# A change to a kernel

A Trainium2 kernel in raw Bass. Each change is traced through the code before it is run; then its result is given, and at the end why.

## The inputs

From the reference program:

~~~python
kernel_name = 'mk_macaron_d1_jaxref_r8_0481f6'
_drawn_inputs = setup_inputs
def setup_inputs(seed: int=0):
    np.random.seed(seed)
    _w = jnp.asarray
    def _L0_attn_setup():
        import jax, jax.numpy as jnp
        import numpy as np
        key = jax.random.key(seed)
        ks = jax.random.split(key, 6)
        B_, S, D, N = (8, 512, 128, 16)
        return {'x': jax.random.normal(ks[0], (B_, S, D), dtype=jnp.float32), 'A': jax.random.normal(ks[1], (N, N), dtype=jnp.float32), 'B': jax.random.normal(ks[2], (D, N), dtype=jnp.float32), 'C': jax.random.normal(ks[3], (N, D), dtype=jnp.float32), 'W_out': jax.random.normal(ks[4], (D, D), dtype=jnp.float32) * 0.02, 'b_out': jax.random.normal(ks[5], (D,), dtype=jnp.float32) * 0.02}
    _L0_attn_in = _L0_attn_setup()
    def _L0_ffn_setup():
        import jax, jax.numpy as jnp
        import numpy as np
        D_IN, D_HID = (128, 512)
        def _ternary(key, shape):
            return jax.random.randint(key, shape, -1, 2).astype(jnp.float32)
        def _tlin(x, w, s):
            return jnp.einsum('bsi,oi->bso', x, w) * s
        key = jax.random.key(seed)
        ks = jax.random.split(key, 12)
        inv = lambda fan: 1.0 / np.sqrt(fan).astype(np.float32)
        return {'x': jax.random.normal(ks[0], (4, 256, D_IN), dtype=jnp.float32), 'w1_w': _ternary(ks[1], (D_HID, D_IN)), 'w1_s': jax.random.uniform(ks[2], (D_HID,), dtype=jnp.float32) * inv(D_IN), 'w2_w': _ternary(ks[3], (D_HID, D_IN)), 'w2_s': jax.random.uniform(ks[4], (D_HID,), dtype=jnp.float32) * inv(D_IN), 'h1_w': _ternary(ks[5], (D_HID, D_HID)), 'h1_s': jax.random.uniform(ks[6], (D_HID,), dtype=jnp.float32) * inv(D_HID), 'h2_w': _ternary(ks[7], (D_HID, D_HID)), 'h2_s': jax.random.uniform(ks[8], (D_HID,), dtype=jnp.float32) * inv(D_HID), 'w3_w': _ternary(ks[9], (D_IN, D_HID)), 'w3_s': jax.random.uniform(ks[10], (D_IN,), dtype=jnp.float32) * inv(D_HID)}
    _L0_ffn_in = _L0_ffn_setup()
    _d = {'L0_attn_x': _L0_attn_in['x'], 'L0_attn_A': _L0_attn_in['A'], 'L0_attn_B': _L0_attn_in['B'], 'L0_attn_C': _L0_attn_in['C'], 'L0_attn_W_out': _L0_attn_in['W_out'], 'L0_attn_b_out': _L0_attn_in['b_out'], 'L0_ffn_w1_w': _L0_ffn_in['w1_w'], 'L0_ffn_w1_s': _L0_ffn_in['w1_s'], 'L0_ffn_w2_w': _L0_ffn_in['w2_w'], 'L0_ffn_w2_s': _L0_ffn_in['w2_s'], 'L0_ffn_h1_w': _L0_ffn_in['h1_w'], 'L0_ffn_h1_s': _L0_ffn_in['h1_s'], 'L0_ffn_h2_w': _L0_ffn_in['h2_w'], 'L0_ffn_h2_s': _L0_ffn_in['h2_s'], 'L0_ffn_w3_w': _L0_ffn_in['w3_w'], 'L0_ffn_w3_s': _L0_ffn_in['w3_s']}
    _x0 = _d['L0_attn_x']
    _d['L0_attn_x'] = jax.random.normal(jax.random.fold_in(jax.random.key(seed), 1), (8, 512, 128), dtype=_x0.dtype)
    del _x0
    return _d
def setup_inputs(seed=0):
    import zlib
    import numpy as np
    out = dict(_drawn_inputs(seed))
    spreads = {}
    factors = {}
    for name, (base, spread) in spreads.items():
        noise = np.random.default_rng([zlib.crc32(name.encode()), seed]).standard_normal(out[name].shape)
        drawn = base * np.exp(spread * noise) if base else spread * noise
        out[name] = jnp.asarray(drawn.astype(out[name].dtype))
    for name, factor in factors.items():
        out[name] = (out[name] * factor).astype(out[name].dtype)
    return out
~~~

## The kernel

This version passes the check below. Parts that the changes do not touch are left out, as marked.

~~~python
from contextlib import ExitStack
import concourse.bass as bass
from concourse import mybir
F32 = mybir.dt.float32
F32R = mybir.dt.float32r
I32 = mybir.dt.int32
U16 = mybir.dt.uint16
ALU = mybir.AluOpType
ACT = mybir.ActivationFunctionType
P = 128
SEQS = 8
LENGTH = 512
STATES = 16
HALVES = 2
SEQH = SEQS // HALVES
BLOCKS = 8
ROUNDS = BLOCKS - 1
STEPS = LENGTH // BLOCKS
CHUNKS = 8
CSTEPS = STEPS // CHUNKS
SCOLS = SEQH * BLOCKS
HCOLS = CSTEPS * SCOLS
N = HALVES * HCOLS
FIRST = 3
SKIP = 1
FIRST_PASS = CHUNKS - FIRST - SKIP
HID = 512
# ... lines 28 to 39 stand in the diff
        def bank(name):
            return ctx.enter_context(nc.psum_tensor(name, [P, N], F32))
        def sem(name):
            return ctx.enter_context(nc.semaphore(name))
# ... lines 44 to 50 stand in the diff
        w_hi = sb("w_hi", [P, WOFF[5]], F32R)
        w_lo = sb("w_lo", [P, WOFF[5]], F32R)
        y1_hi = sb("y1_hi", [P, KT, N], F32R)
        y1_lo = sb("y1_lo", [P, KT, N], F32R)
        y2_hi = sb("y2_hi", [P, KT, N], F32R)
        y2_lo = sb("y2_lo", [P, KT, N], F32R)
        y3_hi = sb("y3_hi", [P, KT, N], F32R)
        y3_lo = sb("y3_lo", [P, KT, N], F32R)
        xn_hi = sb("xn_hi", [P, N], F32R)
        xn_lo = sb("xn_lo", [P, N], F32R)
        y1 = sb("y1", [P, KT, N])
        y23 = sb("y23", [P, KT, N])
        th = sb("th", [P, 2, N])
        u = sb("u", [P, 2, N])
        x_all = sb("x_all", [P, CHUNKS * N])
        x2_all = sb("x2_all", [P, CHUNKS * N])
        lnin = sb("lnin", [P, N])
        x1c = sb("x1c", [P, N])
        outb = sb("outb", [P, N])
        xnt_f = sb("xnt_f", [P, N])
        xnt_m = sb("xnt_m", [P, N])
        xn2 = sb("xn2", [P, N])
        xb_all = sb("xb_all", [P, CHUNKS * HCOLS])
        ne_cnt = sb("ne_cnt", [P, len(PIECES)])
# ... lines 75 to 80 left out
        mask = sb("mask", [P, 6])
        ones = sb("ones", [P, 1])
        a_raw = sb("a_raw", [P, P])
        a_mix = sb("a_mix", [P, P], F32R)
        b_rep = sb("b_rep", [P, 2 * STATES])
# ... lines 86 to 92 left out
        xt_all = x2_all
        st_f = sb("st_f", [P, QT, 6])
        st_m = sb("st_m", [P, QT, 6])
        mv_f = sb("mv_f", [P, QT, 2])
        mv_m = sb("mv_m", [P, QT, 2])
        ve_f = sb("ve_f", [P, QT])
        ve_m = sb("ve_m", [P, QT])
        rs_f = sb("rs_f", [P, QT])
        rs_m = sb("rs_m", [P, QT])
        nmean = sb("nmean", [P, QT])
        nbias = sb("nbias", [P, QT])
        spare = sb("spare", [P, 1])
        spare_act = sb("spare_act", [P, 1])
        mhalf = sb("mhalf", [P, QT])
        epsc = sb("epsc", [P, QT])
# ... lines 108 to 127 left out
        ld_w = [sem(f"ld_w{i}") for i in range(len(PIECES))]
# ... lines 129 to 131 left out
        ld_scan = sem("ld_scan")
        ld_x0 = [sem(f"ld_x0_{i}") for i in range(2)]
# ... lines 134 to 138 left out
        w_hi_ready = sem("w_hi_ready")
        w3_hi_ready = sem("w3_hi_ready")
        w_lo1_ready = sem("w_lo1_ready")
# ... lines 142 to 152 left out
        var = {k: sem(f"var_{k}") for k in "fm"}
        veps = {k: sem(f"veps_{k}") for k in "fm"}
        rstd = {k: sem(f"rstd_{k}") for k in "fm"}
        normed = {k: sem(f"normed_{k}") for k in "fm"}
        feat = {k: sem(f"feat_{k}") for k in "fm"}
        normed_first = sem("normed_first")
# ... lines 159 to 185 left out
        step_t = sem("step_t")
        step_h = sem("step_h")
        ends_r = sem("ends_r")
        h_ne_r = sem("h_ne_r")
        h_nes_r = sem("h_nes_r")
        agree_mm = sem("agree_mm")
        again_r = sem("again_r")
        att_mm = sem("att_mm")
        x2_r = sem("x2_r")
        x2_saved = sem("x2_saved")
        y3_hi_half = sem("y3_hi_half")
        y3_lo_half = sem("y3_lo_half")
        l4_mm_half = sem("l4_mm_half")
        l4_out_half = sem("l4_out_half")
        out_half = sem("out_half")
# ... lines 201 to 206 stand in the diff
        def cols(t, c, width=N):
            return t[:, bass.ds(c * width, width)]
        def l1_banks(g, m, late=False):
            if late:
                return B1_LATE[m]
            if isinstance(g, int) and g <= 1:
                return (B1_START if g == 0 else B1_NEXT)[m]
            return B1[m]
        def turned(g):
            return 0 if isinstance(g, int) and g <= 1 else g - 2
        def span(t):
            return slice(t * SCOLS, (t + 1) * SCOLS)
        def by_seq(t):
            return t.rearrange("p (s b) -> p s b", s=SEQH)
        def slot(c):
            return (c - FIRST) % CHUNKS if isinstance(c, int) else c - FIRST
        @block.tensor
        def _(pe):
            def split_mm(out, layer, k, m, hi, lo, first, last, gen, high=True):
                pairs = ([(w_hi, hi), (w_hi, lo)] if high else []) + ([(w_lo, hi), (w_lo, lo)] if gen else [])
                for i, (w, y) in enumerate(pairs):
                    mm = nc.tensor.matmul(out, wtile(w, layer, k, m), y, start=first and i == 0,
                                          stop=last and i == len(pairs) - 1)
                return mm
            def middle_tokens(mid, att):
                pe.wait_ge(l4_out, mid + 1)
                wait(pe, x2_r, att)
                for q in range(QT):
                    mm = nc.tensor.transpose(MI[:, q * P:(q + 1) * P], x1c[:, q * P:(q + 1) * P], ident[:, :])
                mm.then_inc(tok["m"], 1)
            def front_tokens(g):
# ... lines 238 to 241 left out
                for q in range(QT):
                    mm = nc.tensor.transpose(FR[:, q * P:(q + 1) * P], lnin[:, q * P:(q + 1) * P], ident[:, :])
                mm.then_inc(tok["f"], 1)
            def to_features(kind, src, bankt, g):
                pe.wait_ge(normed[kind], g + 1)
                if kind == "f" and not (isinstance(g, int) and g <= 1):
# ... lines 248 to 250 left out
                for q in range(QT):
                    mm = nc.tensor.transpose(bankt[:, q * P:(q + 1) * P], src[:, q * P:(q + 1) * P], ident[:, :])
                mm.then_inc(feat[kind], 1)
# ... lines 254 to 337 left out
            def last_layer4(g, r, gen):
                def part(half, ks):
                    cut = slice(half * HCOLS, (half + 1) * HCOLS)
                    for k in ks:
                        mm = split_mm(B4_LAST[half][:, cut], 4, k, 0, y3_hi[:, k, cut], y3_lo[:, k, cut], k == 0, k == KT - 1, gen)
                    return mm
                for k in range(KT - 1):
# ... lines 345 to 349 left out
                    part(0, [k])
                    part(1, [k])
                pe.wait_ge(y3_lo_half, r + 1)
                part(0, [KT - 1]).then_inc(l4_mm_half, 1)
                pe.wait_ge(y3_lo_dve, (KT - 1) * (g + 1))
                part(1, [KT - 1]).then_inc(l4_mm, 1)
            def x_times_b(c):
                pe.wait_ge(xn2_r, c + 1)
                wait(pe, step_h, (c - SKIP) * CSTEPS)
                for j in range(2 * HALVES):
                    half = j % HALVES
                    mm = nc.tensor.matmul(SC[j * 2 * STATES:(j + 1) * 2 * STATES, 0:HCOLS], b_rep[:, :],
                                          xn2[:, half * HCOLS:(half + 1) * HCOLS], start=True, stop=True)
# ... lines 363 to 375 left out
            def attention(gb, c):
                pe.wait_ge(step_h, (gb + FIRST_PASS + 1) * CSTEPS)
                wait(pe, x2_r, gb)
                for half in range(HALVES):
                    mm = nc.tensor.matmul(MI[:, half * HCOLS:(half + 1) * HCOLS], cw_mix[:, half, :], h[:, :],
                                          start=True, stop=True)
                mm.then_inc(att_mm, 1)
            def early_turn(g, gen, mid, scan):
# ... lines 384 to 408 left out
                step(5)
                layer1(g + 1, 2, gen)
                layer3(g, 1, gen)
                step(6)
                layer3(g, 2, gen)
                step(7)
                layer1(g + 1, 3, gen)
                layer3(g, 3, gen)
                if isinstance(mid, int) and mid == 0:
                    pe.wait_ge(ld_scan, 48)
                x_times_b(mid)
                to_features("f", xnt_f, FR, g + 2)
            def zeros(n):
                for _ in range(n):
                    nc.tensor.matmul(SC[:, :], y3_lo[:, 0, 0:P], y3_lo[:, 0, :], start=True, stop=True)
# ... lines 424 to 430 stand in the diff
                pe.wait_ge(w_lo1_ready, 1)
                for b in range(2):
                    nc.tensor.matmul(out[b][:, :], w[b][1], xn_hi[:, :], start=False, stop=False)
                pe.wait_ge(xn_lo_r, 1)
                for b in range(2):
                    nc.tensor.matmul(out[b][:, :], w[b][0], xn_lo[:, :], start=False, stop=False)
                    mm = nc.tensor.matmul(out[b][:, :], w[b][1], xn_lo[:, :], start=False, stop=True)
                mm.then_inc(l1_mm, 1)
            def first_layer2(k, ms=range(KT)):
                pe.wait_ge(y1_hi_r[k], 1)
                if k < KT - 1:
                    pe.wait_ge(y1_lo_r, k + 1)
                for m in ms:
                    if k == 0 and m == 2:
                        pe.wait_ge(y1_r, 3)
                    w = wtile(w_hi, 2, k, m)
# ... lines 447 to 449 left out
            def first_layer3(y, gen, *pairs):
                for k, m in pairs:
                    w = wtile(w_hi, 3, k, m)
# ... lines 453 to 455 left out
                    if gen:
                        mm = nc.tensor.matmul(B3_FIRST[m][:, :], wtile(w_lo, 3, k, m), y[:, k, :], start=False,
                                              stop=k == KT - 1 and low)
                return mm
            def first_turn(gen):
                pe.wait_ge(y1_lo_last, 1)
                if gen:
                    pe.wait_ge(w_lo_ready, 1)
                for m in range(KT):
                    if gen:
                        for k in range(KT):
                            w = wtile(w_lo, 2, k, m)
                            nc.tensor.matmul(B2[m][:, :], w, y1_hi[:, k, :], start=False, stop=False)
                            nc.tensor.matmul(B2[m][:, :], w, y1_lo[:, k, :], start=False, stop=False)
                    nc.tensor.matmul(B2[m][:, :], wtile(w_hi, 2, KT - 1, m), y1_lo[:, KT - 1, :], start=False,
# ... lines 471 to 477 stand in the diff
                pe.wait_ge(y2_hi_r, 2)
                first_layer3(y2_hi, gen, (0, 1), (1, 0), (1, 1))
                pe.wait_ge(y2_lo_pool, 1)
                first_layer3(y2_lo, gen, (0, 0), (0, 1))
                pe.wait_ge(y2_lo_dve, 1)
                first_layer3(y2_lo, gen, (1, 0), (1, 1))
                pe.wait_ge(y2_hi_r, 3)
                first_layer3(y2_hi, gen, (2, 0), (2, 1), (0, 2), (1, 2))
                pe.wait_ge(y2_hi_r, 4)
                first_layer3(y2_hi, gen, (3, 0))
                pe.wait_ge(y2_lo_pool, 2)
                first_layer3(y2_lo, gen, (2, 0), (0, 2))
                pe.wait_ge(y2_lo_dve, 2)
                first_layer3(y2_lo, gen, (3, 0)).then_inc(l3_mm, 1)
# ... lines 492 to 500 left out
                to_features("f", xnt_f, FR, 2)
            def middle_turn(g, gen, c):
# ... lines 503 to 520 left out
                if c > 0:
                    to_features("f", xnt_f, FR, g + 1)
# ... lines 523 to 548 left out
            def turn(k, g, gen, att, scan, joined=True):
# ... lines 550 to 565 left out
                to_features("f", xnt_f, FR, g + 1)
# ... lines 567 to 580 left out
            def round_(r, gen):
# ... lines 582 to 585 left out
                else:
# ... lines 587 to 593 left out
                    to_features("f", xnt_f, FR, gb + CHUNKS)
# ... lines 595 to 616 left out
            def more_rounds(gen):
                with pe.Fori(1, ROUNDS) as r:
                    round_(r, gen)
            more = pe.alloc_register("more")
            pe.wait_ge(zeros_set, 1)
            zeros(WARM)
            pe.wait_ge(ld_id, 16)
            for q in range(QT):
                if q < QT - 1:
                    pe.wait_ge(normed_first, q + 1)
                else:
                    pe.wait_ge(normed["f"], 1)
                bankt = FR if q < QT // 2 else F[1]
                mm = nc.tensor.transpose(bankt[:, q * P:(q + 1) * P], xnt_f[:, q * P:(q + 1) * P], ident[:, :])
                if q == QT // 2 - 1:
# ... lines 632 to 639 stand in the diff
            first_layer2(0)
            pe.wait_ge(ld_cw, 32)
            pe.wait_ge(u_r, 2)
            nc.tensor.matmul(SC[:, 0:P], ct[:, :], wout[:, :], start=True, stop=True).then_inc(cw_mm, 1)
# ... lines 644 to 649 stand in the diff
            pe.wait_ge(cw_ready, 2)
            nc.tensor.matmul(SC[0:1, 0:1], ne_sum[:, :], ones[:, :], start=True, stop=True).then_inc(gen_mm, 1)
            first_layer2(2, range(KT - 1, KT))
            first_layer2(3)
            pe.wait_ge(gen_ready, 1)
            is_general = pe.value_load(general[0:1, 0:1], min_val=0, max_val=1)
            pe.reg_mov(more, 1)
            with pe.If(is_general == 0):
                first_round(False)
            with pe.If_ne(more, 0):
                with pe.If(is_general == 0):
                    more_rounds(False)
                with pe.If(is_general != 0):
                    first_round(True)
                    with pe.If_ne(more, 0):
                        more_rounds(True)
        @block.vector
        def _(dve):
            def statistics(kind, g, tile, st, mv):
                for q in range(QT):
                    i = nc.vector.bn_stats(st[:, q, :], tile[:, q * P:(q + 1) * P])
                i.then_inc(bns[kind], 1)
                dve.wait_ge(bns[kind], g + 1)
                nc.vector.memset(spare[:, :], 0.0)
                for q in range(QT):
                    i = nc.vector.bn_aggr(mv[:, q, :], st[:, q, :])
                i.then_inc(var[kind], 1)
            def first_stats(g):
# ... lines 678 to 681 left out
                statistics("f", g, cols(xt_all, g), st_f, mv_f)
            def front_stats(g):
                dve.wait_ge(tok["f"], g + 1 - CHUNKS)
                statistics("f", g, FR, st_f, mv_f)
            def mean_negated(g):
                dve.wait_ge(var["f"], g + 1)
                wait(dve, nbias_r, turned(g))
                nc.vector.tensor_scalar(nmean[:, :], mv_f[:, :, 0], -1.0, None, ALU.mult).then_inc(nmean_r, 1)
# ... lines 690 to 692 left out
            def normalise(kind, g, bankt, mv, rs, out):
                dve.wait_ge(rstd[kind], g + 1)
                wait(dve, feat[kind], g)
                for q in range(QT):
                    i = nc.vector.tensor_scalar(out[:, q * P:(q + 1) * P], bankt[:, q * P:(q + 1) * P],
                                                mv[:, q, 0:1], rs[:, q:q + 1], ALU.subtract, ALU.mult)
                i.then_inc(normed[kind], 1)
            def xn_low(g):
                dve.wait_ge(xn_hi_r, g + 1)
                nc.vector.tensor_tensor(xn_lo[:, :], FR[:, :], xn_hi[:, :].bitcast(F32), ALU.subtract).then_inc(xn_lo_r, 1)
            def gate(g, m, late=False):
                dve.wait_ge(th_r, 4 * g + m + 1)
                wait(dve, y1_r, 4 * g + m - 1)
                nc.vector.scalar_tensor_tensor(out=u[:, m % 2, :], in0=th[:, m % 2, :], scalar=1.0,
                                               in1=l1_banks(g, m, late)[0][:, :],
                                               op0=ALU.add, op1=ALU.mult).then_inc(u_r, 1)
            def gated(g, m, late=False):
# ... lines 710 to 714 left out
                nc.vector.scalar_tensor_tensor(out=y1[:, m, :], in0=l1_banks(g, m, late)[1][:, :],
                                               scalar=s12h[:, m:m + 1], in1=u[:, m % 2, :],
                                               op0=ALU.mult, op1=ALU.mult).then_inc(y1_r, 1)
# ... lines 718 to 724 left out
            def low1(g):
                dve.wait_ge(y1_hi_r[KT - 1], g + 1)
                nc.vector.tensor_tensor(y1_lo[:, KT - 1, :], y1[:, KT - 1, :], y1_hi[:, KT - 1, :].bitcast(F32),
                                        ALU.subtract).then_inc(y1_lo_last, 1)
            def low(g, k, hi_r, y, y_hi, y_lo, out_sem):
                dve.wait_ge(hi_r, 4 * g + k + 1)
                nc.vector.tensor_tensor(y_lo[:, k, :], y[:, k, :], y_hi[:, k, :].bitcast(F32), ALU.subtract).then_inc(out_sem, 1)
            def layer4(phase, g, c):
                dve.wait_ge(l4_mm, g + 1)
                if phase == 0:
# ... lines 735 to 737 left out
                    res, dst = cols(x_all, c), x1c[:, :]
                else:
# ... lines 740 to 742 left out
                    res, dst = cols(x2_all, c), outb[:, :]
                nc.vector.scalar_tensor_tensor(out=dst, in0=B4[:, :], scalar=s3h[:, :], in1=res,
                                               op0=ALU.mult, op1=ALU.add).then_inc(l4_out, 1)
            def scan_low(n, t):
                dve.wait_ge(step_t, n * CSTEPS + t + 1)
                nc.vector.tensor_tensor(h[0:64, span(t)], SC[0:64, span(CSTEPS + t)], h[0:64, span(t)].bitcast(F32),
                                        ALU.subtract).then_inc(step_h, 1)
            def attention(gb, c):
# ... lines 751 to 754 left out
                nc.vector.scalar_tensor_tensor(out=lnin[:, :], in0=MI[:, :], scalar=sc[:, 4 * KT + 1:4 * KT + 2],
                                               in1=cols(x_all, slot(c)), op0=ALU.add, op1=ALU.add).then_inc(x2_r, 1)
# ... lines 757 to 760 left out
            def mix_parts(i):
                if i == 0:
                    dve.wait_ge(parts, 1)
                    dve.wait_ge(cw_ready, 2)
                    for i, raw in enumerate((a_raw, cw_rep)):
                        nc.vector.tensor_tensor(part_lo[:, i, :], raw[:, :], part_hi[:, i, :].bitcast(F32), ALU.subtract).then_inc(parts, 1)
                    return
                dve.wait_ge(ld_scan, 48)
                for i in range(3):
                    nc.vector.tensor_scalar(part_own[:, i, :], part_hi[:, min(i, 1), :].bitcast(F32), mask[:, 2 * i:2 * i + 1], None,
                                            ALU.mult).then_inc(parts, 1)
            def mix(i):
                dve.wait_ge(parts, 6)
                out = (a_mix[:, :], cw_mix[:, 0, :], cw_mix[:, 1, :])[i]
                nc.vector.scalar_tensor_tensor(out=out, in0=part_lo[:, min(i, 1), :], scalar=mask[:, 2 * i + 1:2 * i + 2],
                                               in1=part_own[:, i, :], op0=ALU.mult, op1=ALU.add).then_inc(mixed, 1)
# ... lines 777 to 828 left out
            def middle_turn(g, c):
# ... lines 830 to 852 left out
                else:
# ... lines 854 to 857 left out
                    normalise("f", g + 1, FR, mv_f, rs_f, xnt_f)
# ... lines 859 to 873 left out
            def turn(k, g, att, scan, joined=True):
# ... lines 875 to 885 left out
                normalise("f", g + 1, FR, mv_f, rs_f, xnt_f)
# ... lines 887 to 903 left out
            def last_results(g, r):
                low(g, 1, y3_hi_r, y23, y3_hi, y3_lo, y3_lo_dve)
                low(g, 2, y3_hi_r, y23, y3_hi, y3_lo, y3_lo_dve)
                last_low(slice(0, HCOLS), y3_hi_half, r + 1, y3_lo_half)
                last_low(slice(HCOLS, N), y3_hi_r, 4 * g + 4, y3_lo_dve)
# ... lines 909 to 914 left out
            def last_low(part, ready, value, out_sem):
                dve.wait_ge(ready, value)
                nc.vector.tensor_tensor(y3_lo[:, KT - 1, part], y23[:, KT - 1, part], y3_hi[:, KT - 1, part].bitcast(F32),
                                        ALU.subtract).then_inc(out_sem, 1)
            def last_layer4(half, out_sem):
                cut = slice(half * HCOLS, (half + 1) * HCOLS)
                nc.vector.scalar_tensor_tensor(out=outb[:, cut], in0=B4_LAST[half][:, cut], scalar=s3h[:, :],
                                               in1=cols(x2_all, CHUNKS - 1)[:, cut], op0=ALU.mult, op1=ALU.add).then_inc(out_sem, 1)
            def count(i):
                off, width = PIECES[i]
                dve.wait_ge(ld_w[i], 16)
                nc.vector.reduce_max(ne_cnt[:, i:i + 1], w_raw[:, off:off + width].bitcast(U16)[:, 0::2],
                                     axis=mybir.AxisListType.X).then_inc(ne_ready, 1)
            nc.vector.memset(y3_lo[:, 0, :].bitcast(F32), 0.0).then_inc(zeros_set, 1)
            nc.vector.memset(h[:, span(CSTEPS - 1)].bitcast(F32), 0.0)
            nc.vector.memset(h_first[:, :].bitcast(F32), 0.0)
            nc.vector.memset(ones[:, :], 1.0)
            nc.vector.memset(epsc[:, :], EPS)
            nc.vector.memset(mhalf[:, :], -0.5).then_inc(set_up, 1)
            for q in range(QT):
                if q % 2 == 0:
                    dve.wait_ge(ld_x0[q // 2], 16)
                i = nc.vector.bn_stats(st_f[:, q, :], cols(xt_all, 0)[:, q * P:(q + 1) * P])
            i.then_inc(bns["f"], 1)
            dve.wait_ge(bns["f"], 1)
            nc.vector.memset(spare[:, :], 0.0)
# ... lines 941 to 946 stand in the diff
            dve.wait_ge(set_up, 3)
# ... lines 948 to 964 stand in the diff
            layer1(0, 2)
            count(3)
            layer1(0, 3)
            xn_low(1)
            count(4)
            dve.wait_ge(ne_ready, COUNTED)
            dve.wait_ge(ne_act, len(PIECES) - COUNTED)
            nc.vector.reduce_sum(ne_sum[:, :], ne_cnt[:, :], axis=mybir.AxisListType.X).then_inc(ne_ready, 1)
            off, width = PIECES[-1]
            nc.vector.tensor_copy(w_hi[:, off:off + width], w_raw[:, off:off + width]).then_inc(w3_hi_ready, 1)
            dve.wait_ge(gen_mm, 1)
            nc.vector.tensor_scalar(general[:, :], SC[0:1, 0:1], 0.0, None, ALU.is_gt).then_inc(gen_ready, 1)
            first_stats(2)
            normalise("f", 2, cols(xt_all, 2), mv_f, rs_f, xnt_f)
# ... lines 979 to 989 left out
            nc.vector.tensor_tensor(y1_lo[:, 2, :], y1[:, 2, :], y1_hi[:, 2, :].bitcast(F32), ALU.subtract).then_inc(y1_lo_r, 1)
# ... lines 991 to 1001 left out
            def round_(r):
# ... lines 1003 to 1005 left out
                else:
# ... lines 1007 to 1012 left out
                    normalise("f", gb + CHUNKS, FR, mv_f, rs_f, xnt_f)
# ... lines 1014 to 1023 left out
                if isinstance(r, int):
# ... lines 1025 to 1029 left out
                    nc.vector.reduce_sum(h_nes[:, :], h_ne[:, :, :].rearrange("p s b -> p (s b)"),
                                         axis=mybir.AxisListType.X).then_inc(h_nes_r, 1)
# ... lines 1032 to 1048 left out
        def _(act):
# ... lines 1050 to 1088 left out
            def keep_xb(c):
                act.wait_ge(xb_mm, c + 1)
                place = (c + FIRST) % CHUNKS if isinstance(c, int) else c + FIRST
                nc.scalar.copy(cols(xb_all, place, HCOLS), SC[:, 0:HCOLS]).then_inc(sc_set, 1)
            def inject(n, c):
                act.wait_ge(step_h, n * CSTEPS)
                nc.scalar.copy(SC[:, 0:HCOLS], cols(xb_all, c, HCOLS)).then_inc(sc_set, 1)
            def normalise(g, between=lambda: None):
                act.wait_ge(nbias_r, turned(g) + 1)
                wait(act, feat["f"], g)
                for q in range(QT):
                    if q == QT // 2:
                        between()
                    i = nc.scalar.activation(xnt_f[:, q * P:(q + 1) * P], cols(xt_all, g)[:, q * P:(q + 1) * P],
                                             ACT.Identity, bias=nbias[:, q:q + 1], scale=rs_f[:, q:q + 1])
                i.then_inc(normed["f"], 1)
# ... lines 1105 to 1199 left out
            def last_turn(g, r):
                for m in range(KT):
                    gelu2(g, m)
                if isinstance(r, int):
                    act.wait_ge(again_r, 1)
                    act.reg_load(need, again[0:1, 0:1])
                for m in range(KT - 1):
                    gelu3(g, m, banks=B3_LAST)
                act.wait_ge(l3_mm, 4 * g + KT)
                act.wait_ge(y2_lo_dve, 2 * g + 2)
                wait(act, l4_mm, g)
                s = sc[:, 3 * KT + KT - 1:3 * KT + KT]
                for part, ready in ((slice(0, HCOLS), y3_hi_half), (slice(HCOLS, N), y3_hi_r)):
                    nc.scalar.activation(y23[:, KT - 1, part], B3_LAST[KT - 1][:, part], ACT.Gelu, scale=s)
                    nc.scalar.activation(y3_hi[:, KT - 1, part], B3_LAST[KT - 1][:, part], ACT.Gelu, scale=s).then_inc(ready, 1)
            def count(i):
                off, width = PIECES[i]
# ... lines 1217 to 1252 stand in the diff
            nc.scalar.copy(cw_rep[:, :], SC[:, 0:P]).then_inc(cw_ready, 1)
            nc.scalar.copy(part_hi[:, 1, :], SC[:, 0:P]).then_inc(cw_ready, 1)
            front(1)
            act.wait_ge(ld_w[5], 16)
            count(5)
            y1_high(0, 3)
            act.wait_ge(ld_w[6], 16)
            count(6)
            hi_part(4)
            hi_part(5)
            for m in range(KT - 1):
                gelu2(0, m)
            layer1(1, 0)
            gelu2(0, 3)
            layer1(1, 1)
# ... lines 1268 to 1276 left out
            act.wait_ge(ld_scan, 48)
            nc.scalar.copy(part_hi[:, 0, :], a_raw[:, :]).then_inc(parts, 1)
# ... lines 1279 to 1297 left out
                        scan_step(n + 1, t)
                    front(gb + CHUNKS)
                    layer1_late(gb + CHUNKS)
                    turn(gb + CHUNKS, (n + 2, 2))
                with act.Fori(1, CHUNKS - 2) as k:
                    turn(gb + k + CHUNKS, (n + k + 2, k + 2))
                turn(gb + 2 * CHUNKS - 2, None)
                last_turn(gb + 2 * CHUNKS - 1, r)
            need = act.alloc_register("need_act")
            round_(0)
            with act.If_ne(need, 0):
                with act.Fori(1, ROUNDS) as r:
                    round_(r)
        @block.gpsimd
        def _(pool):
# ... lines 1313 to 1319 stand in the diff
                pool.wait_ge(y1_hi_r[m], g + 1)
                wait(pool, l2_mm, 4 * g)
                pool.tensor_tensor(y1_lo[:, m, :], y1[:, m, :], y1_hi[:, m, :].bitcast(F32),
                                   ALU.subtract).then_inc(y1_lo_r if m < KT - 1 else y1_lo_last, 1)
            def low(g, k, hi_r, per, y, y_hi, y_lo, out_sem, free):
                pool.wait_ge(hi_r, 4 * g + k + 1)
                wait(pool, *free)
                pool.tensor_tensor(y_lo[:, k, :], y[:, k, :], y_hi[:, k, :].bitcast(F32), ALU.subtract).then_inc(out_sem, 1)
            def layer1(g, ms=range(KT - 1)):
                for m in ms:
                    low1(g, m)
            def bias(g):
                pool.wait_ge(rstd["f"], g + 1)
                pool.wait_ge(nmean_r, turned(g) + 1)
                wait(pool, normed["f"], g)
                pool.tensor_tensor(nbias[:, :], nmean[:, :], rs_f[:, :], ALU.mult).then_inc(nbias_r, 1)
            def early_turn(g, mid):
                inverse_std("f", g + 2, mv_f, ve_f, rs_f)
                bias(g + 2)
                inverse_std("m", mid, mv_m, ve_m, rs_m)
                rest(g, True)
            def middle_turn(g, c):
                if c > 0:
                    inverse_std("f", g + 1, mv_f, ve_f, rs_f)
                inverse_std("m", g - 1, mv_m, ve_m, rs_m)
                rest(g, True)
            def turn(k, g):
                last = isinstance(k, int) and k == CHUNKS - 1
                if not last:
                    inverse_std("f", g + 1, mv_f, ve_f, rs_f)
                rest(g, not last)
            def rest(g, nxt):
                low(g, 0, y2_hi_r, 2, y23, y2_hi, y2_lo, y2_lo_pool, (l3_mm, 4 * g))
                low(g, 2, y2_hi_r, 2, y23, y2_hi, y2_lo, y2_lo_pool, (l3_mm, 4 * g))
                if nxt:
                    layer1(g + 1, range(1))
                low(g, 0, y3_hi_r, 2, y23, y3_hi, y3_lo, y3_lo_pool, (l4_mm, g))
# ... lines 1357 to 1378 stand in the diff
            inverse_std("f", 2, mv_f, ve_f, rs_f)
            for k in (0, 2):
                low(0, k, y2_hi_r, 2, y23, y2_hi, y2_lo, y2_lo_pool, (l3_mm, 0))
            low1(1, 0)
            low1(1, 1)
            low(0, 0, y3_hi_r, 2, y23, y3_hi, y3_lo, y3_lo_pool, (l4_mm, 0))
            early_turn(1, 0)
            early_turn(2, 1)
            with pool.Fori(3, FIRST_PASS + SKIP + 1) as k:
                early_turn(k, k - 1)
            middle_turn(CHUNKS - 2, 0)
            middle_turn(CHUNKS - 1, 1)
            def round_(r):
                gb = r * CHUNKS
                if isinstance(r, int):
                    middle_turn(CHUNKS, 2)
                else:
                    inverse_std("f", gb + CHUNKS, mv_f, ve_f, rs_f)
                    layer1(gb + CHUNKS)
                    turn(0, gb + CHUNKS)
                turn(1, gb + 1 + CHUNKS)
                with pool.Fori(2, CHUNKS - 2) as k:
                    turn(k, gb + k + CHUNKS)
                turn(CHUNKS - 2, gb + 2 * CHUNKS - 2)
                turn(CHUNKS - 1, gb + 2 * CHUNKS - 1)
            round_(0)
            pool.wait_ge(again_r, 1)
            need = pool.value_load(again[0:1, 0:1], min_val=0, max_val=1)
            with pool.If(need != 0):
                with pool.Fori(1, ROUNDS) as r:
# ... lines 1409 to 1424 stand in the diff
            with sp.Fori(0, CHUNKS - 2) as k:
                save_x1(k)
            def round_(r):
                gb = r * CHUNKS
                for c in range(2):
                    sp.wait_ge(x2_r, gb + c + 1)
                    sp.dma_start(cols(x2_all, c), lnin[:, :]).then_inc(x2_saved, 16)
                    if isinstance(r, int):
                        save_x1(CHUNKS - 2 + c)
                with sp.Fori(0, CHUNKS - 2) as k:
                    sp.wait_ge(x2_r, gb + k + 3)
                    sp.dma_start(cols(x2_all, k + 2), lnin[:, :]).then_inc(x2_saved, 16)
                    sp.wait_ge(l4_out, gb + k + CHUNKS + 1)
                    sp.dma_start(outT[:, bass.ds(k * N, N)], outb[:, :]).then_inc(out_sem, 16)
                k = CHUNKS - 2
                sp.wait_ge(l4_out, gb + k + CHUNKS + 1)
                sp.dma_start(outT[:, k * N:(k + 1) * N], outb[:, :]).then_inc(out_sem, 16)
                k = CHUNKS - 1
                if isinstance(r, int):
                    sp.wait_ge(again_r, 1)
                    sp.reg_load(need, again[0:1, 0:1])
                sp.wait_ge(l4_out_half, r + 1)
                sp.dma_start(outT[:, k * N:k * N + HCOLS], outb[:, 0:HCOLS]).then_inc(out_half, 16)
                sp.wait_ge(l4_out, gb + k + CHUNKS + 1)
                sp.dma_start(outT[:, k * N + HCOLS:(k + 1) * N], outb[:, HCOLS:N]).then_inc(out_sem, 16)
            need = sp.alloc_register("need_sp")
            round_(0)
            with sp.If_ne(need, 0):
                with sp.Fori(1, ROUNDS) as r:
                    round_(r)
                sp.wait_ge(out_sem, 16 * CHUNKS * ROUNDS)
                sp.wait_ge(out_half, 16 * ROUNDS)
            with sp.If_eq(need, 0):
                sp.wait_ge(out_sem, 16 * CHUNKS)
                sp.wait_ge(out_half, 16)
def kernel(**inputs):
    import numpy as np
    import concourse.bacc as _bacc
    from concourse import mybir as _mybir
    from concourse.bass_utils import run_bass_kernel_spmd as _run
    v = {k[3:]: np.asarray(a) for k, a in inputs.items()}
    tiles = lambda w: np.ascontiguousarray(w.T.reshape(-1, P, w.shape[0]).transpose(1, 0, 2)).reshape(P, -1)
    col = lambda s: s.reshape(-1, P).T
    x = np.roll(v["attn_x"].reshape(HALVES, SEQH, BLOCKS, CHUNKS, CSTEPS, P), -FIRST, axis=3).transpose(3, 0, 4, 1, 2, 5)
    ablk = np.zeros((2, HALVES, 2, STATES, 2, HALVES, 2, STATES), np.float32)
    for half in range(HALVES):
        ablk[:, half, :, :, :, half, :, :] = v["attn_A"].T[:, None, None, :]
    own = np.kron(np.eye(2), np.ones((STATES, 1)))
    half_own = [np.kron(np.ones((2, 1)), np.kron(np.eye(HALVES)[:, half:half + 1], own)) for half in range(HALVES)]
# ... lines 1474 to 1480 stand in the diff
        "Ablk": ablk.reshape(P, P),
        "Brep": np.ascontiguousarray(np.tile(v["attn_B"], (1, 2))),
        "CTrep": np.ascontiguousarray(np.tile(v["attn_C"].T, (1, SEQS))),
        "WoutT": np.ascontiguousarray(v["attn_W_out"].T),
        "ident": np.eye(P, dtype=np.float32),
        "mask": np.concatenate([np.tile(own, (2 * HALVES, 1))] + half_own, axis=1).astype(np.float32),
    }
    nc = _bacc.Bacc("TRN2", target_bir_lowering=False, num_devices=1)
    args = [nc.dram_tensor(f"in_{n}", a.shape, _mybir.dt.from_np(a.dtype), kind="ExternalInput").ap()
            for n, a in arrays.items()]
    out = nc.dram_tensor("out", (P, CHUNKS * N), F32, kind="ExternalOutput").ap()
    build(nc, *args, out)
    r = _run(nc, [{f"in_{n}": a for n, a in arrays.items()}], core_ids=[0])
    o = np.asarray(r.results[0]["out"]).reshape(P, CHUNKS, HALVES, CSTEPS, SEQH, BLOCKS)
    return np.ascontiguousarray(o.transpose(2, 4, 5, 1, 3, 0)).reshape(SEQS, LENGTH, P)
~~~

## The check

Each version is built for the chip and then run in the instruction-level simulator with its race detector on. The run must end, and the outputs must be finite and agree with the reference within bounds. A version can fail by a data race, a semaphore race, a deadlock, NaN or inf, wrong values, a read of memory that it has not written, or a refusal by the build. The simulator fills memory that was never written with NaN and refuses most reads of bytes that still belong to an earlier tile.

## Change 1, to the kernel above

~~~diff
--- before.py
+++ after.py
@@ -28,12 +28,12 @@
 KT = HID // P
 QT = N // P
 EPS = 1e-5
-WARM = 19
+WARM = 12
 def wait(engine, sem, value):
     if isinstance(value, int) and value <= 0:
         return
     engine.wait_ge(sem, value)
-def build(nc, xT, xtok, w1T, w2T, h1T, h2T, w3T, scales, Ablk, Brep, CTrep, WoutT, ident_d, mask_d, outT):
+def build(nc, xT, xtok, w12T, h1T, h2T, w3T, scales, Ablk, Brep, CTrep, WoutT, ident_d, mask_d, outT):
     with ExitStack() as ctx:
         def sb(name, shape, dt=F32):
             return ctx.enter_context(nc.sbuf_tensor(name, shape, dt))
@@ -44,7 +44,7 @@
         WCOLS = [HID, HID, KT * HID, KT * HID, KT * P]
         WOFF = [sum(WCOLS[:i]) for i in range(6)]
         HALF = KT * HID // 2
-        PIECES = [(0, HID), (HID, HID)] + [(WOFF[2] + i * HALF, HALF) for i in range(4)] + [(WOFF[4], KT * P)]
+        PIECES = [(0, 2 * P), (2 * P, 2 * HID - 2 * P)] + [(WOFF[2] + i * HALF, HALF) for i in range(4)] + [(WOFF[4], KT * P)]
         COUNTED = 5
         fill = sb("fill", [P, 480])
         w_raw = sb("w_raw", [P, WOFF[5]])
@@ -201,6 +201,9 @@
         out_sem = sem("out_sem")
         block = ctx.enter_context(nc.Block())
         def wtile(w, layer, k, m):
+            if layer < 2:
+                off = (2 * m + layer) * P
+                return w[:, off:off + P]
             width = P if layer == 4 else HID
             off = WOFF[layer] + k * width + m * P
             return w[:, off:off + P]
@@ -424,7 +427,7 @@
             def first_layer1():
                 out = l1_banks(0, 0)
                 w = [[wtile(part, layer, 0, 0) for part in (w_hi, w_lo)] for layer in (0, 1)]
-                pe.wait_ge(w_hi_ready, 2)
+                pe.wait_ge(w_hi_ready, 1)
                 pe.wait_ge(xn_hi_r, 1)
                 for b in range(2):
                     nc.tensor.matmul(out[b][:, :], w[b][0], xn_hi[:, :], start=True, stop=False)
@@ -471,7 +474,7 @@
                                      stop=True).then_inc(l2_mm, 1)
                 layer1(1, 0, gen)
                 layer1(1, 1, gen)
-                pe.wait_ge(w_hi_ready, len(PIECES) - 1)
+                pe.wait_ge(w_hi_ready, len(PIECES))
                 pe.wait_ge(w3_hi_ready, 1)
                 pe.wait_ge(y2_hi_r, 1)
                 first_layer3(y2_hi, gen, (0, 0))
@@ -632,8 +635,9 @@
                     mm.then_inc(feat_first, 1)
             mm.then_inc(feat["f"], 1)
             first_layer1()
+            pe.wait_ge(w_lo1_ready, 2)
             layer1(0, 1, True)
-            pe.wait_ge(w_lo1_ready, 2)
+            pe.wait_ge(w_lo1_ready, 3)
             layer1(0, 2, True)
             layer1(0, 3, True)
             pe.wait_ge(w_hi_ready, 4)
@@ -644,6 +648,7 @@
             pe.wait_ge(y1_r, 2)
             to_features("f", xnt_f, FR, 1)
             first_layer2(1)
+            pe.wait_ge(w_hi_ready, 5)
             first_layer2(2, range(KT - 1))
             pe.wait_ge(ne_ready, COUNTED + 1)
             pe.wait_ge(set_up, 1)
@@ -941,6 +946,10 @@
             for q in range(QT):
                 i = nc.vector.bn_aggr(mv_f[:, q, :], st_f[:, q, :])
             i.then_inc(var["f"], 1)
+            dve.wait_ge(rstd["f"], 1)
+            for q in range(QT):
+                nc.vector.tensor_scalar(xnt_f[:, q * P:(q + 1) * P], cols(xt_all, 0)[:, q * P:(q + 1) * P], mv_f[:, q, 0:1],
+                                        rs_f[:, q:q + 1], ALU.subtract, ALU.mult).then_inc(normed_first if q < QT - 1 else normed["f"], 1)
             dve.wait_ge(ld_sc, 16)
             nc.vector.tensor_scalar(s1h[:, :], sc[:, 0:KT], 0.5, None, ALU.mult).then_inc(set_up, 1)
             nc.vector.tensor_scalar(s3h[:, :], sc[:, 4 * KT:4 * KT + 1], 0.5, None, ALU.mult).then_inc(set_up, 1)
@@ -948,17 +957,13 @@
             nc.vector.tensor_tensor(s12h[:, :], s1h[:, :], sc[:, KT:2 * KT], ALU.mult).then_inc(set_up, 1)
             dve.wait_ge(set_up, 4)
             count(0)
-            dve.wait_ge(rstd["f"], 1)
-            for q in range(QT):
-                nc.vector.tensor_scalar(xnt_f[:, q * P:(q + 1) * P], cols(xt_all, 0)[:, q * P:(q + 1) * P], mv_f[:, q, 0:1],
-                                        rs_f[:, q:q + 1], ALU.subtract, ALU.mult).then_inc(normed_first if q < QT - 1 else normed["f"], 1)
-            count(1)
             dve.wait_ge(xn_hi_r, 1)
             nc.vector.tensor_tensor(xn_lo[:, 0:N // 2], FR[:, 0:N // 2], xn_hi[:, 0:N // 2].bitcast(F32), ALU.subtract)
             nc.vector.tensor_tensor(xn_lo[:, N // 2:N], F[1][:, N // 2:N], xn_hi[:, N // 2:N].bitcast(F32),
                                     ALU.subtract).then_inc(xn_lo_r, 1)
             first_stats(1)
             mean_negated(1)
+            count(1)
             count(2)
             layer1(0, 0)
             layer1(0, 1)
@@ -1217,36 +1222,36 @@
                 nc.scalar.activation(xb_all[:, (i - COUNTED) * HALF:(i - COUNTED) * HALF + width],
                                      w_raw[:, off:off + width].bitcast(U16)[:, 0::2], ACT.Copy,
                                      accum_out=ne_cnt[:, i:i + 1]).then_inc(ne_act, 1)
-            def hi_part(i):
-                off, width = PIECES[i]
+            def hi_part(i, cut=slice(None)):
                 act.wait_ge(ld_w[i], 16)
+                lo, hi, _ = cut.indices(PIECES[i][1])
+                off, width = PIECES[i][0] + lo, hi - lo
                 nc.scalar.copy(w_hi[:, off:off + width], w_raw[:, off:off + width]).then_inc(w_hi_ready, 1)
+            act.dma_start(xt_all[:, N // 2:N], xtok[:, N // 2:N]).then_inc(ld_x0[1], 16)
             act.dma_start(ident[:, :], ident_d).then_inc(ld_id, 16)
             act.dma_start(sc[:, :], scales).then_inc(ld_sc, 16)
             act.dma_start(ct[:, :], CTrep).then_inc(ld_cw, 16)
             act.dma_start(wout[:, :], WoutT).then_inc(ld_cw, 16)
-            act.dma_start(a_raw[:, :], Ablk).then_inc(ld_scan, 16)
-            act.dma_start(b_rep[:, :], Brep).then_inc(ld_scan, 16)
-            act.dma_start(mask[:, :], mask_d).then_inc(ld_scan, 16)
             act.wait_ge(set_up, 1)
             nc.scalar.activation(spare_act[:, :], epsc[:, 0:1], ACT.Gelu)
             hi_part(0)
-            hi_part(1)
             act.wait_ge(feat_first, 1)
             nc.scalar.copy(xn_hi[:, 0:N // 2], FR[:, 0:N // 2])
             act.wait_ge(feat["f"], 1)
             nc.scalar.copy(xn_hi[:, N // 2:N], F[1][:, N // 2:N]).then_inc(xn_hi_r, 1)
-            hi_part(2)
+            hi_part(1, slice(0, 2 * P))
+            hi_part(1, slice(2 * P, None))
             act.wait_ge(ld_sc, 16)
             act.wait_ge(set_up, 4)
             layer1(0, 0)
-            hi_part(3)
+            hi_part(2)
             layer1(0, 1)
             y1_high(0, 0)
             def beside_normalisation():
                 layer1(0, 2)
                 y1_high(0, 1)
             normalise(1, beside_normalisation)
+            hi_part(3)
             layer1(0, 3)
             y1_high(0, 2)
             act.wait_ge(cw_mm, 1)
@@ -1313,7 +1318,7 @@
             def inverse_std(kind, g, mv, ve, rs):
                 pool.wait_ge(var[kind], g + 1)
                 pool.tensor_tensor(ve[:, :], mv[:, :, 1], epsc[:, :], ALU.add).then_inc(veps[kind], 1)
-                pool.wait_ge(veps[kind], g + 1)
+                pool.wait_ge(veps[kind], g if kind == "f" else g + 1)
                 wait(pool, normed[kind], g)
                 pool.tensor_tensor(rs[:, :], ve[:, :], mhalf[:, :], ALU.pow).then_inc(rstd[kind], 1)
             def low1(g, m):
@@ -1357,22 +1362,20 @@
                 if nxt:
                     layer1(g + 1, range(1, KT - 1))
             pool.wait_ge(set_up, 1)
-            inverse_std("f", 0, mv_f, ve_f, rs_f)
+            pool.wait_ge(var["f"], 1)
+            pool.tensor_scalar(rs_f[:, :], mv_f[:, :, 1], EPS, -0.5, ALU.add, ALU.pow).then_inc(rstd["f"], 1)
             pool.wait_ge(normed["f"], 1)
-            pool.wait_ge(ld_w[0], 16)
-            pool.wait_ge(ld_w[1], 16)
-            pool.wait_ge(w_hi_ready, 2)
-            for half in range(2):
-                part = [w[:, 0:WOFF[2]].rearrange("p (l n) -> p l n", l=2)[:, :, half * HID // 2:(half + 1) * HID // 2]
-                        for w in (w_lo, w_raw, w_hi)]
-                pool.tensor_tensor(part[0], part[1], part[2].bitcast(F32), ALU.subtract).then_inc(w_lo1_ready, 1)
+            for i, (lo, hi) in enumerate(((0, 2 * P), (2 * P, 4 * P), (4 * P, 2 * HID))):
+                pool.wait_ge(w_hi_ready, i + 1)
+                pool.tensor_tensor(w_lo[:, lo:hi], w_raw[:, lo:hi], w_hi[:, lo:hi].bitcast(F32),
+                                   ALU.subtract).then_inc(w_lo1_ready, 1)
             inverse_std("f", 1, mv_f, ve_f, rs_f)
             bias(1)
             layer1(0, range(KT))
             pool.wait_ge(gen_ready, 1)
             is_general = pool.value_load(general[0:1, 0:1], min_val=0, max_val=1)
             with pool.If(is_general != 0):
-                pool.wait_ge(w_hi_ready, len(PIECES) - 1)
+                pool.wait_ge(w_hi_ready, len(PIECES))
                 pool.wait_ge(w3_hi_ready, 1)
                 pool.tensor_tensor(w_lo[:, WOFF[2]:], w_raw[:, WOFF[2]:], w_hi[:, WOFF[2]:].bitcast(F32),
                                    ALU.subtract).then_inc(w_lo_ready, 1)
@@ -1409,16 +1412,17 @@
                     round_(r)
         @block.sync
         def _(sp):
-            for i in range(2):
-                sp.dma_start(xt_all[:, i * N // 2:(i + 1) * N // 2], xtok[:, i * N // 2:(i + 1) * N // 2]).then_inc(ld_x0[i], 16)
-            for i, (w, lo, hi) in enumerate(((w1T, 0, HID), (w2T, 0, HID), (h1T, 0, HALF), (h1T, HALF, 2 * HALF),
-                                             (h2T, 0, HALF), (h2T, HALF, 2 * HALF), (w3T, 0, KT * P))):
+            sp.dma_start(xt_all[:, 0:N // 2], xtok[:, 0:N // 2]).then_inc(ld_x0[0], 16)
+            for i, (w, lo) in enumerate(((w12T, 0), (w12T, 2 * P), (h1T, 0), (h1T, HALF), (h2T, 0), (h2T, HALF), (w3T, 0))):
                 if i == 2:
                     sp.dma_start(cols(xt_all, 1), xtok[:, N:2 * N]).then_inc(ld_x1, 16)
                 off, width = PIECES[i]
-                sp.dma_start(w_raw[:, off:off + width], w[:, lo:hi]).then_inc(ld_w[i], 16)
+                sp.dma_start(w_raw[:, off:off + width], w[:, lo:lo + width]).then_inc(ld_w[i], 16)
             sp.dma_start(xt_all[:, 2 * N:], xtok[:, 2 * N:]).then_inc(ld_x, 16)
             sp.dma_start(x_all[:, :], xT).then_inc(ld_xall, 16)
+            sp.dma_start(a_raw[:, :], Ablk).then_inc(ld_scan, 16)
+            sp.dma_start(b_rep[:, :], Brep).then_inc(ld_scan, 16)
+            sp.dma_start(mask[:, :], mask_d).then_inc(ld_scan, 16)
             def save_x1(k):
                 sp.wait_ge(l4_out, k + 1)
                 sp.dma_start(cols(x_all, k), x1c[:, :]).then_inc(x1_saved, 16)
@@ -1474,7 +1478,9 @@
     arrays = {
         "xT": np.ascontiguousarray(x.transpose(5, 0, 1, 2, 3, 4)).reshape(P, -1),
         "xtok": np.ascontiguousarray(x.reshape(CHUNKS, QT, P, P).transpose(2, 0, 1, 3)).reshape(P, -1),
-        "w1T": tiles(v["ffn_w1_w"]), "w2T": tiles(v["ffn_w2_w"]), "h1T": tiles(v["ffn_h1_w"]),
+        "w12T": np.ascontiguousarray(np.stack([tiles(v[n]).reshape(P, KT, P) for n in ("ffn_w1_w", "ffn_w2_w")],
+                                              axis=2)).reshape(P, -1),
+        "h1T": tiles(v["ffn_h1_w"]),
         "h2T": tiles(v["ffn_h2_w"]), "w3T": tiles(v["ffn_w3_w"]),
         "scales": np.ascontiguousarray(np.concatenate(
             [col(v[n]) for n in ("ffn_w1_s", "ffn_w2_s", "ffn_h1_s", "ffn_h2_s", "ffn_w3_s", "attn_b_out")], axis=1)),
~~~

### Trace

Step 1. The hunks, in order.
- `WARM` goes from 19 to 12, which sets the number of `zeros` matmuls into SC. `build` takes `w12T` instead of `w1T, w2T`.
- `PIECES[0]` and `PIECES[1]` become 256 and 768 columns.
- `wtile` gets an interleaved offset for layers 0 and 1.
- `first_layer1` waits `w_hi_ready` 1.
- The layer 3 wait becomes `len(PIECES)`.
- PE waits `w_lo1_ready` 2 before `layer1(0, 1)` and 3 before `layer1(0, 2)`. A new wait for `w_hi_ready` 5 comes before `first_layer2(2, ...)`.
- DVE normalises generation 0 before the scale preparation, and `count(1)` moves after `mean_negated(1)`.
- ACT: `hi_part` takes a `cut`, the order of parts changes, one token DMA moves in and three `ld_scan` DMAs move out.
- Pool: the `veps` wait for kind "f" becomes `g`, the first inverse deviation is one `tensor_scalar`, and `w_lo` is made in three pieces.
- SP: the DMA list changes. Host: the `w12T` array.

Step 2. Sizes. SCOLS = 4*8 = 32, CSTEPS = 8, HCOLS = 256, N = 512, KT = 4, QT = 4. WOFF = 0, 512, 1024, 3072, 5120, 5632 and HALF = 1024. PIECES = (0,256), (256,768), (1024,1024), (2048,1024), (3072,1024), (4096,1024), (5120,512). They tile 0 to 5632 with no hole.

Step 3. Does the host layout match `wtile`? `tiles(w1)` is [128, 512], reshaped to [128, 4, 128]. Stacking on axis 2 gives [128, 4, 2, 128]. The flat column of output tile m and layer l is (2m + l)*128, which is `off = (2 * m + layer) * P`. For m = 3, l = 1 it is 896 to 1024, inside WOFF[2]. The DMAs take `w[:, lo:lo + width]`: w12T 0:256 and 256:1024, h1T and h2T in two 1024s, w3T 0:512. All match their sources' widths. Any omitted user of layers 0 and 1 that goes through `wtile` follows the new layout.

Step 4. `w_hi_ready` by hand. ACT raises it with `hi_part(0)` (1: columns 0:256), `hi_part(1, slice(0, 2 * P))`, `hi_part(1, slice(2 * P, None))`, then 2, 3, 4 and 5. `cut.indices(768)` gives (0,256), so off 256 width 256; then (256,768), so off 512 width 512. The uncut case gives the whole piece. Values: 2 covers 256:512, 3 covers 512:1024, 4 covers 1024:2048, 5 covers 2048:3072, 6 and 7 cover h2. The total is 7 = `len(PIECES)`, so the two raised waits can be met. All increments come from one in-order engine, so each threshold has one meaning.

Step 5. Does PE read `w_hi` too early? `first_layer1` reads columns 0:256 after value 1. `layer1(0, 1)` reads 256:512 with no direct `w_hi_ready` wait of its own in print. It follows `pe.wait_ge(w_lo1_ready, 2)`, and Pool's second increment follows `pool.wait_ge(w_hi_ready, 2)`, so the order is transitive. m = 2 and 3 read 512:1024 after `w_lo1_ready` 3, hence after 3. `first_layer2(0)` and `(1)` read k = 0 and 1, columns 1024:2048, after the unchanged wait for 4. k = 2 and 3 begin at 2048, and `pe.wait_ge(w_hi_ready, 5)` stands before them.

Step 6. Pool's removed `ld_w` waits. Pool reads `w_raw` in three ranges. ACT's `hi_part` does `act.wait_ge(ld_w[i], 16)` before the copy that raises `w_hi_ready`, so DMA, ACT and Pool form a chain. Pool's ranges 0:256, 256:512, 512:1024 equal the ranges behind values 1, 2, 3.

Step 7. The first inverse deviation. `pool.tensor_scalar(rs_f, mv_f[:, :, 1], EPS, -0.5, ALU.add, ALU.pow)` computes (var + eps)^-0.5 with two immediates on [128, 4] SBUF operands. Pool touches no PSUM here. `mv_f` is complete at `var["f"]` 1, and DVE overwrites it only in `first_stats(1)`, after its own wait for `rstd["f"]` 1.

Step 8. Is the `veps` count consistent? Generation 0 no longer raises `veps["f"]`. For g = 1 Pool's add raises it to 1 and the wait asks for 1; g = 2 gives 2, and so on through the loops, since every g gets one call. Kind "m" starts at 0 and keeps g + 1. A wait on `veps["f"]` elsewhere would now be one behind. `statistics`, `normalise`, `mean_negated` and `bias` hold none in print; lines 678 to 681 of `first_stats` and other parts are left out, so this stays unproved there.

Step 9. DVE order. It waits `rstd["f"]` 1, normalises four blocks (three raise `normed_first`, the last `normed["f"]`), and only then waits `ld_sc`. The token halves were both awaited through `ld_x0[0]` and `ld_x0[1]`; the second is now filled from ACT's queue into columns 256:512, with its own semaphore, and that DMA precedes any ACT wait. `set_up` still reaches 2 to 4 on DVE, and nothing needed for `rstd` asks beyond 1.

Step 10. Could the start deadlock? DVE normalises, PE transposes, and ACT, after `hi_part(0)`, copies `xn_hi`. DVE makes `xn_lo` after `count(0)`, which needs `ld_w[0]` only. Pool raises `w_lo1_ready` to 1 after `normed["f"]` 1, so `first_layer1` finishes. ACT does both cuts of part 1 before `layer1(0, 0)`, so Pool reaches 3 without PE's layer 1 matmuls. ACT's `hi_part(2)` follows `layer1(0, 0)`, before PE needs 4.

Step 11. The later part of the start. ACT's `normalise(1)` needs `nbias_r` 1: Pool's three subtractions, then `inverse_std("f", 1)` and `bias(1)`. DVE gives `var` 2 and `nmean_r` before `count(1)`. `hi_part(3)` follows `normalise(1)`. PE asks for 5 only after `to_features(..., 1)`, which already needed `normed["f"]` 2, so no PE product is missing between. `y1_high(0, 2)` comes after `hi_part(3)`, and PE needs it only in `first_layer2(2)`, after the 5.

Step 12. Counts. DVE still does pieces 0 to 4 and ACT pieces 5 and 6, so `ne_ready` reaches 5 and then 6. `count(1)` waits `ld_w[1]`, an SP DMA behind no wait.

Step 13. The moved scan loads. `a_raw`, `b_rep` and `mask` still add 16 each to `ld_scan`; every printed reader asks for 48, or comes after ACT's `parts` increment behind that wait. They are issued before `save_x1`, so SP does not hold them back. The DMA page's caution about a shared semaphore concerns partial counts, and 48 is the full total.

Step 14. Fewer `zeros` matmuls change only timing: their SC result is overwritten with `start=True`, and the PE order to the next SC matmul remains.

Step 15. Weighing. No fault is met in the printed lines. The riskiest new access is PE's `layer1(0, 1, True)` on `w_hi` columns 256:512; `pe.wait_ge(w_lo1_ready, 2)` with Pool's `pool.wait_ge(w_hi_ready, i + 1)` closes it. What remains is a possible unseen `veps["f"]` wait, which would show as a deadlock. The forecast is that the version will pass.

Verdict before the run: it passes the check (chance of passing: 84 in 100).

### Result

The version was refused by the build.

~~~text
AssertionError: tensor_scalar on nc.gpsimd: op0=add and op1=pow must each be one of bypass, add, subtract, mult, max, min, is_equal, is_gt, is_ge, is_le, is_lt, the Pool engine's TENSOR_SCALAR op set (neuron-cc: NCC_IXCG966 "Instruction engine check failed (Pool)"; a bit-vector op pair is a Vector-engine-only form there, NCC_IBIR766). not_equal and the bit-vector ops run on nc.vector.tensor_scalar; divide, pow, mod and abs_max on neither engine's tensor_scalar
  line 1498, in kernel: build(nc, *args, out)
  line 1316, in build: @block.gpsimd
  line 1366, in _: pool.tensor_scalar(rs_f[:, :], mv_f[:, :, 1], EPS, -0.5, ALU.add, ALU.pow).then_inc(rstd["f"], 1)
~~~

## Trying a fix

The message rejects the new `pool.tensor_scalar(rs_f[:, :], mv_f[:, :, 1], EPS, -0.5, ALU.add, ALU.pow)`: `op1=pow` is outside the Pool engine's TENSOR_SCALAR set, and the message says that pow runs on neither engine's `tensor_scalar`. Step 7 checked its arithmetic and memory, not whether the engine has the operation. Moving the line to `nc.vector` would therefore fail as well. The kernel's working form is `inverse_std`: a Pool `tensor_tensor` add with `epsc`, a wait on `veps`, then a `tensor_tensor` pow with `mhalf`. Generation 0 must go back to that call. Its add raises `veps["f"]` to 1, so generation 1's add makes it 2, and the wait must again be `g + 1` for both kinds. With `g`, the wait for generation 0 would be 0, and no pow of kind "f" would be ordered after its own add. No other printed Pool `tensor_scalar` exists.

~~~diff
--- before.py
+++ after.py
@@ -1319,5 +1319,5 @@
                 pool.wait_ge(var[kind], g + 1)
                 pool.tensor_tensor(ve[:, :], mv[:, :, 1], epsc[:, :], ALU.add).then_inc(veps[kind], 1)
-                pool.wait_ge(veps[kind], g if kind == "f" else g + 1)
+                pool.wait_ge(veps[kind], g + 1)
                 wait(pool, normed[kind], g)
                 pool.tensor_tensor(rs[:, :], ve[:, :], mhalf[:, :], ALU.pow).then_inc(rstd[kind], 1)
@@ -1363,6 +1363,5 @@
                     layer1(g + 1, range(1, KT - 1))
             pool.wait_ge(set_up, 1)
-            pool.wait_ge(var["f"], 1)
-            pool.tensor_scalar(rs_f[:, :], mv_f[:, :, 1], EPS, -0.5, ALU.add, ALU.pow).then_inc(rstd["f"], 1)
+            inverse_std("f", 0, mv_f, ve_f, rs_f)
             pool.wait_ge(normed["f"], 1)
             for i, (lo, hi) in enumerate(((0, 2 * P), (2 * P, 4 * P), (4 * P, 2 * HID))):
~~~

Both instructions are forms that the starting kernel already builds and runs. `set_up` 1 covers `epsc` and `mhalf`, `var["f"]` 1 covers `mv_f`, and the `veps["f"]` count again equals `g + 1`, which also settles any left-out reader of it. `rstd["f"]` still reaches 1 before DVE normalises. The refusal stopped the build, so the reordered loads, the interleaved weights and the three `w_lo` pieces are still unrun; their printed waits hold, so a pass is likely. Chance of passing: 88 in 100.

The patched version passed the check.

The run confirms that the kernel builds and agrees with the reference once generation 0 uses `inverse_std` again; it was not run on a chip. The patch cures the fault. It gives up the one-instruction form of the first inverse deviation: an add, a wait and a pow return there, while the reordered loads, the interleaved weights and the three `w_lo` pieces stay. Neither of the two edits was run alone.

## Why change 1 failed

The deciding rule comes from the build's message: Pool's `tensor_scalar` takes only the ops of its own list, whatever its operands hold. Before the change, Pool raised to a power only through `tensor_tensor` with the `mhalf` tile, a form that the build accepts. The assertion is raised while `build` traces the Pool block, so the change's schedule was first tested by the patched version.

On a chip. The build refuses this version, so no program exists and nothing reaches a chip.

The trace in hindsight. Step 7 went wrong. It quoted the failing instruction and checked the arithmetic, the shape, the memory and the order of `mv_f`, but never asked whether an ALU op accepted in one Pool instruction form is accepted in another. Step 15's "No fault is met in the printed lines" and its forecast were false for the same reason: the refused line is printed in the diff.

The printed code gave a warning, though not the rule: `inverse_std` spends a tile, `mhalf`, filled with -0.5, and a second instruction to raise to a power through `pool.tensor_tensor`, and `epsc` holds EPS in the same way. No other printed `tensor_scalar` on any engine uses `ALU.pow`.

Step 8 counts the increments rightly: with generation 0 skipped, the add of g leaves `veps["f"]` at g. Its doubt about an unseen `veps["f"]` wait, repeated in step 15 as the risk that remained, was not what failed. The patched version restores the count, so that doubt does not apply to it.

To carry over. When a change adds an instruction or moves an ALU op to another instruction form or engine, check each ALU op against the set allowed for that form on that engine; `pow` is accepted here in Pool's `tensor_tensor` and, by the message, in neither Pool's nor Vector's `tensor_scalar`.
